# A change to a kernel

A Trainium2 kernel in raw Bass. Each change is traced through the code before it is run; then its result is given, and at the end why.

## The inputs

From the reference program:

~~~python
kernel_name = 'mk_cond_seq_d2_seqx_r2_972a48'
~~~

The reference program's inputs, by name, type and shape:

~~~text
x: float32 [8, 512, 512]
cond_256: float32 [8, 128]
L0_cond_attn_gamma_w: float32 [512, 128]
L0_cond_attn_beta_w: float32 [512, 128]
L0_cond_W_q: float32 [512, 512]
L0_cond_W_k: float32 [512, 512]
L0_cond_W_v: float32 [512, 512]
L0_cond_W_o: float32 [512, 512]
L0_cond_attn_alpha_w: float32 [512, 128]
L0_cond_ffn_gamma_w: float32 [512, 128]
L0_cond_ffn_beta_w: float32 [512, 128]
L0_cond_gate_w: float32 [2048, 512]
L0_cond_hidden_w: float32 [2048, 512]
L0_cond_out_w: float32 [512, 2048]
L0_cond_out_b: float32 [512]
L0_cond_ffn_alpha_w: float32 [512, 128]
L1_cond_norm_w: float32 [512, 128]
L1_cond_up_w: float32 [4096, 512]
L1_cond_down_w: float32 [512, 2048]
~~~

## The kernel

This version passes the check below. Parts that the changes do not touch are left out, as marked.

~~~python
import concourse.bass as bass
from concourse import mybir
from contextlib import ExitStack
B, L, D, HD, NH, DH, CD = 8, 512, 512, 2048, 16, 32, 128
KT = D // 128
JT = HD // 128
GR = NH // 4
UN = 16
# ... lines 9 to 17 stand in the diff
STACK = 12 * 16
JOBS_FIRST = (["Q0", "Q1", "V0", "V2"],
              ["K0", "K1", "V1", "V3"])
JOBS_TILE = (["Q0", "Q1", "Q2", "Q3", "V0", "V2", "O0", "O2"],
             ["K0", "R0", "K1", "R1", "K2", "R2", "K3", "R3", "V1", "V3", "O1", "O3"])
JOBS_LAST = (["Q0", "Q1", "O0", "O2"],
# ... lines 24 to 35 stand in the diff
    ctx = ExitStack()
    with ctx:
        base = (nc.sbuf_base + 63) // 64 * 64
        def place(name, shape, dt, at):
            return nc.alloc_sbuf_tensor_at(name, shape, dt, offset=base + at)
        def sem(name):
            return ctx.enter_context(nc.semaphore(name))
        KB = 1024
        W, H, X, SM = 0, 96 * KB, 144 * KB, 209664
        ident = place("ident", [128, 128], F, SM)
        ones = place("ones", [128, 128], F, SM + 512)
        mods = place("mods", [128, B, 8 * KT], F, SM + 1024)
        bo = place("bo", [128, KT], F, SM + 2048)
        wsum = place("wsum", [128, B], F, SM + 2112)
        negmax = place("negmax", [128, NU], F, SM + 2176)
        sums = place("sums", [128, 2, UN], F, SM + 2432)
        rec = place("rec", [128, UN], F, SM + 2560)
        amax = place("amax", [128, 2, KT], F, SM + 2624)
        ascale = place("ascale", [128, 2, KT], F, SM + 2656)
# ... lines 55 to 61 stand in the diff
        sq = place("sq", [128, 2, L], F, X + 40 * KB)
        ss = place("ss", [128, L], F, X + 44 * KB)
        rdiag = place("rdiag", [128, KT, 128], F, X + 46 * KB)
        wq = place("wq", [128, 2, 3, KT, D], R, W)
        QK = place("QK", [96, 2, 2, 4, L], R, W + 48 * KB)
        wo = place("wo", [128, 2, KT, D], R, W + 80 * KB)
        PT = place("PT", [128, 2, 4, 4, 128], F, H + 16 * KB)
        raw_qk = place("raw_qk", [128, 2, KT * D], F, H + 16 * KB)
        stage = place("stage", [128, 4, L], R, X)
        V = place("V", [128, 4, D], F, X + 8 * KB)
        P = place("P", [128, 4, L], F, X + 16 * KB)
        modraw = place("modraw", [128, MODS, D], F, X + 8 * KB)
        O = place("O", [128, 2, GR, L], R, X + 24 * KB)
        raw_vo = place("raw_vo", [128, 2, KT * D], F, X + 24 * KB)
# ... lines 76 to 79 left out
        up = place("up", [128, 2, 2, 2 * D], R, X)
        act = place("act", [128, 2, L], F, X + 32 * KB)
        ytmp = place("ytmp", [128, L], F, X + 56 * KB)
        rawB = place("rawB", [128, JT, 3 * D], F, W)
        dn = place("dn", [128, 2, 2, D], R, X + 16 * KB)
        hidden = place("hidden", [128, 2, 2, L], R, X + 24 * KB)
        prod = place("prod", [128, 2, L], F, X + 36 * KB)
        rawD2 = place("rawD2", [128, 2, D], F, X + 48 * KB)
        rawC = place("rawC", [128, JT, 2 * D], F, W)
# ... lines 89 to 91 left out
        wdq = place("wdq", [128, JT, D], BF, X + 16 * KB)
        q = place("q", [128, 4, L], BF, X + 36 * KB)
        diag = place("diag", [128, 2, KT, 128], F, X + 40 * KB)
        rawD = place("rawD", [128, 2, D], F, X + 56 * KB)
        fac = place("fac", [128, L], F, X + 58 * KB)
        bank = [ctx.enter_context(nc.psum_tensor(f"bank{i}", [128, 512], F)) for i in range(8)]
        S_BANK, T_BANK, PV_BANK, PJ_BANK = (0, 1, 2), (3, 4), 5, (6, 7)
        G_BANK, U_BANK, Y_BANK, C_BANK, N_BANK = 0, 1, (2, 3, 4, 5), 6, 7
        s_const = sem("s_const")
        s_modld = sem("s_modld")
        s_raw = [sem(f"s_raw{i}") for i in range(4)]
        s_xn = sem("s_xn")
        s_xr = sem("s_xr")
        s_store = sem("s_store")
        s_stk = [sem(f"s_stk{i}") for i in range(2)]
        s_wB = [sem(f"s_wB{i}") for i in range(2)]
        s_wC = [sem(f"s_wC{i}") for i in range(2)]
        s_d2 = sem("s_d2")
        s_dd = [sem(f"s_dd{i}") for i in range(2)]
# ... lines 111 to 118 stand in the diff
        s_xh = sem("s_xh")
        s_hi = sem("s_hi")
        s_lo = sem("s_lo")
        s_mod = sem("s_mod")
        s_modv = sem("s_modv")
        s_wh = sem("s_wh")
        s_wl = sem("s_wl")
        s_S = sem("s_S")
        s_nm = sem("s_nm")
        s_exp = sem("s_exp")
# ... lines 129 to 163 left out
        s_bf = sem("s_bf")
# ... lines 165 to 168 left out
        SCALE = (NH / D) ** 0.5
        EYE = ident[:, :].rearrange("p (o q) -> p o q", o=1).to_broadcast([128, KT, 128])
        def spread(v):
            return v.rearrange("p (c o) -> p c o", o=1).to_broadcast([128, KT, 128])
        def mod(b, which, kt):
            return mods[:, b, which * KT + kt:which * KT + kt + 1]
        def square(eng, T, kt, pool=False):
            if kt == 0:
                at_least(eng, s_xn, 16 * (T + 1))
            if kt >= 2:
                eng.wait_ge(s_ss, 3 * T + kt - 1)
            if pool:
                eng.tensor_tensor(sq[:, kt % 2], xn[:, kt], xn[:, kt], ALU.mult).then_inc(s_sq, 1)
            else:
                eng.activation(sq[:, kt % 2], xn[:, kt], ACT.Square).then_inc(s_sq, 1)
        def add_squares(dve, T, i):
            dve.wait_ge(s_sq, 4 * T + i + 2)
            if i == 0:
                dve.tensor_tensor(ss[:, :], sq[:, 0], sq[:, 1], ALU.add).then_inc(s_ss, 1)
            else:
                dve.wait_ge(s_ss, 3 * T + i)
                dve.tensor_tensor(ss[:, :], ss[:, :], sq[:, i - 1], ALU.add).then_inc(s_ss, 1)
        def norm_sum(pe, T, at):
            pe.wait_ge(s_ss, 3 * T + 3)
            for c in range(KT):
# ... lines 194 to 224 stand in the diff
            act_.wait_ge(s_nb, T + 1)
            act_.activation(ss[:, :], bank[at][:, :], ACT.Copy).then_inc(s_nr, 1)
        def norm_mul(dve, T, kt):
            dve.wait_ge(s_nr, T + 1)
            dve.tensor_tensor(xn[:, kt], xn[:, kt], ss[:, :], ALU.mult).then_inc(s_xm, 1)
        def norm_mod(act_, T, b, gamma, beta, kt):
            act_.wait_ge(s_xm, 4 * T + kt + 1)
            act_.activation(xn[:, kt], xn[:, kt], ACT.Identity, scale=mod(b, gamma, kt),
                            bias=mod(b, beta, kt)).then_inc(s_xh, 1)
        def norm_hi(act_, T, par, kt):
            act_.wait_ge(s_xh, 4 * T + kt + 1)
            act_.activation(h[:, par, 0, kt], xn[:, kt], ACT.Copy).then_inc(s_hi, 1)
        def norm_lo(dve, T, par, kt):
            dve.wait_ge(s_hi, 4 * T + kt + 1)
            dve.tensor_tensor(h[:, par, 1, kt], xn[:, kt], h[:, par, 0, kt],
                              ALU.subtract).then_inc(s_lo, 1)
        def h_ready(pe, T):
            pe.wait_ge(s_hi, 4 * T + 4)
            pe.wait_ge(s_lo, 4 * T + 4)
        def job(jobs, b, name):
            i = 0 if name in jobs[0] else 1
            k = jobs[i].index(name)
# ... lines 247 to 249 left out
        def bank_free(pe, jobs, b, name):
            i, before = job(jobs, b, name)
            at_least(pe, s_pjf[i], before)
            return bank[PJ_BANK[i]], s_pj[i]
        def job_done(eng, jobs, b, name):
            i, before = job(jobs, b, name)
            eng.wait_ge(s_pj[i], before + 1)
            return bank[PJ_BANK[i]], s_pjf[i]
        THREE = ((0, 0), (0, 1), (1, 0))
        def project_qk(pe, jobs, b, g, which, first, last):
            name = "QK"[which] + str(g % 4)
            i, _ = job(jobs, b, name)
            if first == 0:
# ... lines 263 to 270 stand in the diff
            i, _ = job(jobs, b, f"V{tt}")
            to = bank[PJ_BANK[i]]
            if first == 0:
                bank_free(pe, jobs, b, f"V{tt}")
            for k in range(first, last):
                kt, (a, c) = k // 3, THREE[k % 3]
                mm = pe.matmul(to[:, :], h[:, 0, a, kt, 128 * tt:128 * tt + 128], wq[:, c, 2, kt],
                               start=(k == 0), stop=(k == 11))
            if last == 12:
                mm.then_inc(s_pj[i], 1)
# ... lines 281 to 285 left out
        def stage_lo(dve, jobs, b, g, which, count):
            src, free = job_done(dve, jobs, b, "QK"[which] + str(g))
            dve.wait_ge(s_qh, count)
            dve.scalar_tensor_tensor(out=stage[:, 2 * which + 1], in0=src[:, :],
                                     scalar=SCALE if which == 0 else 1.0, in1=stage[:, 2 * which],
                                     op0=ALU.mult, op1=ALU.subtract).then_inc(free, 1)
# ... lines 292 to 297 left out
        def scores(pe, b, n):
# ... lines 299 to 303 left out
            pe.matmul(bank[S_BANK[n % 3]][:, :], QK[:, g % 2, 0, hh, 128 * qt:128 * qt + 128],
                      QK[:, g % 2, 1, hh], start=True, stop=True).then_inc(s_S, 1)
        def neg_max(dve, b, n):
            dve.wait_ge(s_S, NU * b + n + 1)
            dve.reduce_max(negmax[:, n:n + 1], bank[S_BANK[n % 3]][:, :], AX.X,
                           negate=True).then_inc(s_nm, 1)
        def probs(act_, b, n):
# ... lines 311 to 315 left out
            act_.activation(P[:, n % 4], bank[S_BANK[n % 3]][:, :], ACT.Exp, bias=negmax[:, n:n + 1],
                            accum_out=sums[:, n // UN % 2, n % UN:n % UN + 1]).then_inc(s_exp, 1)
        def transpose(pe, b, n):
            pe.wait_ge(s_exp, NU * b + n + 1)
            at_least(pe, (s_evA, s_evV)[n % 2], NU // 2 * b + n // 2)
            for kt in range(4):
                mm = pe.transpose(bank[T_BANK[n % 2]][:, 128 * kt:128 * kt + 128],
                                  P[:, n % 4, 128 * kt:128 * kt + 128], ident[:, :])
            mm.then_inc(s_T, 1)
        def evacuate(eng, b, n):
# ... lines 326 to 329 left out
            src = bank[T_BANK[n % 2]][:, :].rearrange("p (k q) -> p k q", k=4)
# ... lines 331 to 334 left out
        def values(pe, b, k, first=0, last=4):
# ... lines 336 to 344 left out
            for kt in range(first, last):
                for hh in range(4):
                    c = (4 * g + hh) * DH
                    mm = pe.matmul(bank[PV_BANK][32 * hh:32 * hh + 32, 128 * qt:128 * qt + 128],
                                   V[:, kt, c:c + DH], PT[:, k % 2, hh, kt],
                                   start=(kt == 0), stop=(kt == 3))
            if last == 4:
                mm.then_inc(s_PV, 1)
        def sums_to_features(pe, jobs, b, g):
            to, done = bank_free(pe, jobs, b, f"R{g}")
            pe.wait_ge(s_rb, GR * b + g + 1)
            for qt in range(4):
                mm = pe.transpose(to[:, 128 * qt:128 * qt + 128],
                                  Rb[:, qt].rearrange("p h d -> p (h d)"), ident[:, :])
            mm.then_inc(done, 1)
        def group_recip(dve, b, g):
            dve.wait_ge(s_exp, NU * b + UN * (g + 1))
            dve.reciprocal(rec[:, :], sums[:, g % 2]).then_inc(s_rec, 1)
# ... lines 363 to 366 left out
        def group_rx(act_, jobs, b, g):
            src, free = job_done(act_, jobs, b, f"R{g}")
            at_least(act_, s_of, GR * b + g)
            act_.activation(Rx[:, :], src[:, :], ACT.Copy).then_inc(free, 1)
        def group_norm(dve, jobs, b, g):
            i, before = job(jobs, b, f"R{g}")
            dve.wait_ge(s_pjf[i], before + 1)
            dve.wait_ge(s_PV, NU // 4 * b + 4 * (g + 1))
            dve.tensor_tensor(Of[:, :], bank[PV_BANK][:, :], Rx[:, :], ALU.mult).then_inc(s_of, 1)
# ... lines 376 to 382 left out
        def attn_out(pe, jobs, b, m):
# ... lines 384 to 387 left out
            for k in range(12):
                g, (a, c) = k // 3, THREE[k % 3]
                mm = pe.matmul(to[:, :], wo[:, a, g, 128 * m:128 * m + 128], O[:, c, g],
                               start=(k == 0), stop=(k == 11))
            mm.then_inc(done, 1)
        def v_read(act_, jobs, b, tt):
            src, free = job_done(act_, jobs, b, f"V{tt}")
            act_.activation(V[:, tt], src[:, :], ACT.Copy).then_inc(free, 1)
        def pe_A(pe, b, last):
            jobs = JOBS_LAST if last else JOBS_TILE
            for n in range(NU):
                g, u = n // UN, n % UN
                if n >= 3:
# ... lines 401 to 407 stand in the diff
                if n == N_SLOT:
                    pe.wait_ge(s_evV, NU // 2 * b + (n - LAG) // 2)
                    norm_sum(pe, b + 1, T_BANK[1])
                if n == ROWS_SLOT:
                    pe.wait_ge(s_evV, NU // 2 * b + (n - LAG) // 2)
                    norm_rows(pe, b + 1, T_BANK[1])
                first, end = VALUE_PARTS[n % 4]
                if n >= VLAG and first < end:
# ... lines 416 to 425 stand in the diff
                    if max(k, 12) < stop:
                        project_qk(pe, jobs, b, g, 1, max(k, 12) - 12, stop - 12)
            for n in range(NU - LAG, NU):
                transpose(pe, b, n)
                if n < NU - 1:
                    first, end = VALUE_PARTS[(n + LAG) % 4]
                    values(pe, b, NU // 4 - 2, first, end)
                if not last:
                    i = n - (NU - LAG)
                    project_v(pe, jobs, b, 0, 4 * i, 4 * i + 4)
# ... lines 436 to 443 left out
                    scores(pe, b + 1, m - 1)
        def act_A(act_, b, last):
            jobs = JOBS_LAST if last else JOBS_TILE
            nb, gamma, beta = (0, F_G, F_B) if last else (b + 1, A_G, A_B)
            def stage_k(g, which):
                act_.wait_ge(s_stk[(g + 1) % 2], STACK * (2 * b + (g + 1) // 2 + 1))
                stage_hi(act_, jobs, b, g, which)
            for n in range(NU):
                g, u = n // UN, n % UN
                if n >= 3:
# ... lines 454 to 461 stand in the diff
                    stage_k(g - 1, 1)
                if u == 4 and g > 0:
                    group_rx(act_, jobs, b, g - 1)
                if u == 8 and g > 0:
# ... lines 466 to 477 stand in the diff
            group_rx(act_, jobs, b, 3)
            if not last:
                act_.wait_ge(s_PV, NU // 4 * (b + 1))
                v_read(act_, jobs, b, 0)
            group_hi(act_, b, 3)
            if not last:
                for tt in range(1, 4):
                    v_read(act_, jobs, b, tt)
                for n in range(3):
                    probs(act_, b + 1, n)
        def dve_A(dve, b, last):
            jobs = JOBS_LAST if last else JOBS_TILE
            for n in range(NU):
# ... lines 491 to 493 left out
                if n >= LAG and (n - LAG) % 2 == 1:
                    evacuate(dve, b, n - LAG)
                if u == 0 and g > 0:
                    group_recip(dve, b, g - 1)
                if u == 1 and g > 0:
                    group_repeat(dve, b, g - 1)
                    if g - 1 < 2 or not last:
                        stage_lo(dve, jobs, b, g - 1, 1, 2 * (GR * b + g + 1) + 2)
                if u == 6 and g > 0:
                    group_norm(dve, jobs, b, g - 1)
                if u == 9 and g > 0:
# ... lines 505 to 514 stand in the diff
            group_recip(dve, b, 3)
            group_repeat(dve, b, 3)
            evacuate(dve, b, NU - 1)
            group_norm(dve, jobs, b, 3)
            group_lo(dve, b, 3)
            dve.wait_ge(s_xr, 16 * (b + 1))
            for m in range(KT):
                src, free = job_done(dve, jobs, b, f"O{m}")
                dve.scalar_tensor_tensor(out=xr[:, m], in0=src[:, :], scalar=mod(b, A_A, m),
# ... lines 524 to 536 stand in the diff
            sp.dma_start(flat(xr), x[b]).then_inc(s_xr, 16)
            for g in range(2 if last else GR):
                if g == 2:
                    sp.wait_ge(s_lo, 4 * (b + 2))
                    sp.dma_start(flat(xn), following).then_inc(s_xn, 16)
                i, before = job(jobs, b, f"K{g}")
                sp.wait_ge(s_pjf[i], before + 1)
                stack(sp, g)
            if last:
                sp.wait_ge(s_lo, 4 * (b + 2))
# ... lines 547 to 562 left out
        def split_up_hi(act_, s, j, p, raw, loaded):
            act_.wait_ge(loaded[p], 16 * (j // 2 + 1) if isinstance(j, int) else 8 * j + 16 - 8 * p)
            at_least(act_, s_U, s - 1)
            act_.activation(up[:, p, 0], raw[:, j, 0:2 * D], ACT.Copy).then_inc(s_uh, 1)
        def split_up_lo(dve, s, j, p, raw):
            dve.wait_ge(s_uh, s + 1)
            dve.tensor_tensor(up[:, p, 1], raw[:, j, 0:2 * D], up[:, p, 0],
                              ALU.subtract).then_inc(s_ul, 1)
        def up_product(pe, s, p, par, half, to, done):
            for k in range(12):
                kt, (a, c) = k // 3, THREE[k % 3]
                mm = pe.matmul(bank[to][:, :], up[:, p, a, D * half + 128 * kt:D * half + 128 * kt + 128],
                               h[:, par, c, kt], start=(k == 0), stop=(k == 11))
            mm.then_inc(done, 1)
# ... lines 577 to 584 left out
        def activate(act_, s, p, j0, func):
            act_.wait_ge(s_G, s + 1)
            at_least(act_, s_mul, s if j0 else s - 1)
            act_.activation(act[:, p], bank[G_BANK][:, :], func).then_inc(s_act, 1)
        def out_product(pe, s, p, first, last):
            for ready in (s_dh, s_dl, s_hh, s_hl):
                pe.wait_ge(ready, s + 1)
            for m in range(KT):
                for k, (a, c) in enumerate(THREE):
                    mm = pe.matmul(bank[Y_BANK[m]][:, :], dn[:, p, a, 128 * m:128 * m + 128],
                                   hidden[:, p, c], start=(first and k == 0), stop=(last and k == 2))
            mm.then_inc(s_O, 1)
        def pe_B_step(pe, s, p, par, j0=False, after0=False):
# ... lines 598 to 601 left out
        def act_B_step(act_, s, j, p, j0=False, nxt=None):
# ... lines 603 to 607 left out
            act_.activation(dn[:, p, 0], rawB[:, j, 2 * D:3 * D], ACT.Copy).then_inc(s_dh, 1)
            act_.wait_ge(s_mul, s + 1)
            act_.activation(hidden[:, p, 0], prod[:, p], ACT.Copy).then_inc(s_hh, 1)
        def dve_B_step(dve, s, j, p, nxt=None):
            raw, _, jn = nxt or (rawB, s_wB, j + 1)
            if raw is not None:
                split_up_lo(dve, s + 1, jn, 1 - p, raw)
            dve.wait_ge(s_act, s + 1)
            dve.wait_ge(s_U, s + 1)
            dve.tensor_tensor(prod[:, p], bank[U_BANK][:, :], act[:, p], ALU.mult).then_inc(s_mul, 1)
            dve.wait_ge(s_dh, s + 1)
            dve.tensor_tensor(dn[:, p, 1], rawB[:, j, 2 * D:3 * D], dn[:, p, 0],
                              ALU.subtract).then_inc(s_dl, 1)
            dve.wait_ge(s_hh, s + 1)
# ... lines 622 to 657 stand in the diff
            pe_B_step(pe, s, 0, par, j0=True)
            at_least(pe, s_y, KT * t)
            pe_B_step(pe, s + 1, 1, par, after0=True)
            with pe.Fori(1, 5) as jj:
                for p in range(2):
                    pe_B_step(pe, s + 2 * jj + p, p, par)
            for j in range(10, JT):
                pe_B_step(pe, s + j, j % 2, par)
                norm_pe(pe, T + 1, j)
            out_product(pe, s + JT - 1, 1, False, True)
        def act_B(act_, t, par, nxt, b_next, gamma, beta):
# ... lines 669 to 675 left out
            with act_.Fori(1, 5) as jj:
                for p in range(2):
                    act_B_step(act_, s + 2 * jj + p, 2 * jj + p, p)
            for j in range(10, JT):
                act_B_step(act_, s + j, j, j % 2, nxt=nxt if j == JT - 1 else None)
                norm_act(act_, T + 1, 1 - par, j, b_next, gamma, beta)
        def dve_B(dve, t, par, nxt):
            T, s = B + t, JT * t
            dve_B_step(dve, s, 0, 0)
            dve_B_step(dve, s + 1, 1, 1)
            with dve.Fori(1, 5) as jj:
                for p in range(2):
# ... lines 688 to 694 stand in the diff
                at_least(dve, s_xo, KT * t + m)
                dve.tensor_scalar(ytmp[:, :], bank[Y_BANK[m]][:, :], bo[:, m:m + 1], mod(t, F_A, m),
                                  ALU.add, ALU.mult).then_inc(s_y, 1)
                dve.wait_ge(s_y, KT * t + m + 1)
                dve.tensor_tensor(xr[:, m], xr[:, m], ytmp[:, :], ALU.add).then_inc(s_xo, 1)
        def sp_B(sp, t, following, first=False, last=False):
            T = B + t
            sp.wait_ge(s_store, 16 * T)
            if first:
                for j in range(8, JT):
# ... lines 705 to 713 left out
            sp.wait_ge(s_lo, 4 * (T + 2))
# ... lines 715 to 719 left out
        def down(pe, t, j, slot, first=False, last=False):
# ... lines 721 to 723 left out
            for m in range(KT):
                mm = pe.matmul(bank[Y_BANK[m]][:, :], wdq[:, j, 128 * m:128 * m + 128], q[:, slot],
                               start=first, stop=last)
            mm.then_inc(s_D, 1)
        def pe_C(pe, t, par, prev=True, cur=True, norm=True):
            T, s = 2 * B + t, JT * (B + t)
            if cur:
                h_ready(pe, T)
                gate_up(pe, s, 0, par)
                if not prev:
                    pe.wait_ge(s_ab, B)
                    pe.matmul(bank[C_BANK][:, 0:B], ones[:, :], wsum[:, :], start=True,
                              stop=True).then_inc(s_wm, 1)
            if prev:
                pe.wait_ge(s_am, JT * t)
                for c in range(4):
                    mm = pe.transpose(bank[N_BANK][:, 128 * c:128 * c + 128],
                                      mx[:, 1 - par, 128 * c:128 * c + 128], ident[:, :])
                mm.then_inc(s_mt, 1)
# ... lines 743 to 745 left out
            if prev:
                pe.wait_ge(s_sc, 6 * (t - 1) + 5)
                pe.matmul(bank[C_BANK][:, :], ones[:, :], diag[:, 0].rearrange("p c q -> p (c q)"),
                          start=True, stop=True).then_inc(s_bs, 1)
                pe.wait_ge(s_sc, 6 * (t - 1) + 6)
                pe.matmul(bank[N_BANK][:, :], ones[:, :], diag[:, 1].rearrange("p c q -> p (c q)"),
                          start=True, stop=True).then_inc(s_bf, 1)
            if cur:
                value_up(pe, s + 1, 1, par)
            if prev:
                down(pe, t - 1, 0, 0, first=True)
            def step(j, r):
                if cur:
                    gate_up(pe, s + j, r % 2, par)
                    value_up(pe, s + j, r % 2, par)
                if prev:
                    down(pe, t - 1, j - 1, (r - 1) % 4)
            with pe.Fori(0, 2) as i:
                for r in range(4):
                    step(4 * i + (2 + r), 2 + r)
# ... lines 766 to 772 stand in the diff
                down(pe, t - 1, JT - 1, 3, last=True)
        def act_C(act_, t, par, prev=True, cur=True, norm=True):
            T, s = 2 * B + t, JT * (B + t)
            def step(j, p, j0=False, end=False, jp=None):
                if not cur:
                    return
                if not end:
                    split_up_hi(act_, s + j + 1, j + 1, 1 - p, rawC, s_wC)
                elif norm:
                    split_up_hi(act_, s + j + 1, 0, 1 - p, rawC, s_wC)
# ... lines 783 to 788 left out
            if prev:
                act_.wait_ge(s_bf, t)
                act_.wait_ge(s_y, KT * (B + t - 1))
                act_.activation(fac[:, :], bank[N_BANK][:, :], ACT.Copy).then_inc(s_fc, 1)
            if cur:
                with act_.Fori(0, 2) as i:
                    for r in range(4):
                        step(4 * i + (2 + r), r % 2, jp=hid[:, 4 * i + r])
            for j in range(10, JT):
                step(j, j % 2, end=(j == JT - 1))
                if norm:
                    norm_act(act_, T + 1, 1 - par, j, t + 1, C_G, ZERO)
        def dve_C(dve, t, par, prev=True, cur=True, norm=True):
            T, s = 2 * B + t, JT * (B + t)
            def product(j, p, jp):
# ... lines 804 to 806 left out
                dve.tensor_tensor(to, bank[U_BANK][:, :], act[:, p], ALU.mult).then_inc(s_mul, 1)
# ... lines 808 to 814 left out
            def quantise(j, slot, src, reuse):
                dve.tensor_tensor(src, src, bank[C_BANK][:, :], ALU.mult).then_inc(s_qm, 1)
# ... lines 817 to 819 left out
                dve.tensor_scalar(q[:, slot], src, ROUND, -ROUND, ALU.add, ALU.add).then_inc(s_q, 1)
            def scales():
                n = 6 * (t - 1)
                dve.wait_ge(s_mt, t)
                dve.reduce_max(amax[:, 0], bank[N_BANK][:, :].rearrange("p (c f) -> p c f", c=KT),
# ... lines 825 to 828 left out
                dve.reciprocal(ascale[:, 0], amax[:, 1]).then_inc(s_sc, 1)
                dve.tensor_scalar(afac[:, :], amax[:, 1], wmean[:, 3:4], None, ALU.mult).then_inc(s_sc, 1)
                dve.wait_ge(s_sc, n + 4)
                dve.scalar_tensor_tensor(out=diag[:, 0], in0=EYE, scalar=127.0, in1=spread(ascale[:, 0]),
                                         op0=ALU.mult, op1=ALU.mult).then_inc(s_sc, 1)
                dve.tensor_tensor(diag[:, 1], EYE, spread(afac[:, :]), ALU.mult).then_inc(s_sc, 1)
            def weights_mean():
                dve.wait_ge(s_wm, 1)
                dve.reduce_sum(wmean[:, 0:1], bank[C_BANK][:, 0:B], AX.X).then_inc(s_wc, 1)
                dve.wait_ge(s_wc, 1)
                dve.tensor_scalar(wmean[:, 1:2], wmean[:, 0:1], 1.0 / (D * HD), 1e-5, ALU.mult,
                                  ALU.max).then_inc(s_wc, 1)
                dve.wait_ge(s_wc, 2)
                dve.reciprocal(wmean[:, 2:3], wmean[:, 1:2]).then_inc(s_wc, 1)
                dve.tensor_scalar(wmean[:, 3:4], wmean[:, 1:2], 1.0 / 127, None, ALU.mult).then_inc(s_wc, 1)
                dve.wait_ge(s_wc, 4)
            def weights_quantise(j, p):
                dve.wait_ge(s_dd[p], 16 * (j // 2 + 1) if isinstance(j, int) else 8 * j + 16 - 8 * p)
                w = rawD[:, p]
                dve.tensor_scalar(w, w, wmean[:, 2:3], -1.0, ALU.mult, ALU.max).then_inc(s_wq, 1)
                dve.wait_ge(s_wq, 3 * j + 1)
                dve.tensor_scalar(w, w, 1.0, ROUND, ALU.min, ALU.add).then_inc(s_wq, 1)
                dve.wait_ge(s_wq, 3 * j + 2)
                dve.tensor_scalar(wdq[:, j], w, -ROUND, None, ALU.add).then_inc(s_wq, 1)
            if cur:
                split_up_lo(dve, s + 1, 1, 1, rawC)
            if prev:
# ... lines 856 to 863 left out
            if prev:
# ... lines 865 to 870 left out
            if prev:
# ... lines 872 to 875 left out
            def step(j, r, jp=None, ahead=True, end=False):
                if cur:
                    if not end:
                        split_up_lo(dve, s + j + 1, j + 1, 1 - r % 2, rawC)
                    elif norm:
                        split_up_lo(dve, s + j + 1, 0, 1 - r % 2, rawC)
                    product(j, r % 2, jp)
                if prev and ahead:
                    quantise(j + 2, (r + 2) % 4, hid[:, j], True)
                if not prev:
                    weights_quantise(j, r % 2)
                if cur:
                    maximum(j, r % 2)
            with dve.Fori(0, 2) as i:
                for r in range(4):
# ... lines 891 to 898 stand in the diff
                dve.wait_ge(s_fc, t)
                for m in range(KT):
                    n = KT * (B + t - 1) + m + 1
                    dve.wait_ge(s_xo, n - 1)
                    dve.tensor_tensor(ytmp[:, :], bank[Y_BANK[m]][:, :], fac[:, :],
                                      ALU.mult).then_inc(s_y, 1)
                    dve.wait_ge(s_y, n)
                    dve.tensor_tensor(xr[:, m], xr[:, m], ytmp[:, :], ALU.add).then_inc(s_xo, 1)
        def sp_C(sp, t, prev=True, following=None):
            T = 2 * B + t
            if not prev:
# ... lines 910 to 917 left out
                sp.dma_start(flat(xr), x2[t - 1]).then_inc(s_xr, 16)
            if following is not None:
                sp.wait_ge(s_lo, 4 * (T + 2))
                sp.dma_start(flat(xn), following).then_inc(s_xn, 16)
            if prev:
                sp.wait_ge(s_xo, KT * (B + t))
                sp.dma_start(out[t - 1], flat(xr)).then_inc(s_store, 16)
        block_ = ctx.enter_context(nc.Block())
        @block_.gpsimd
        def _(pool):
# ... lines 928 to 939 stand in the diff
            sp.dma_start(raw_qk[:, 0], wA[0]).then_inc(s_raw[0], 16)
            sp.dma_start(condT[:, :], cond).then_inc(s_modld, 16)
            sp.dma_start(modraw[:, :, :], modw).then_inc(s_modld, 16)
            sp.dma_start(bo[:, :], outb).then_inc(s_modld, 16)
            sp.dma_start(raw_qk[:, 1], wA[1]).then_inc(s_raw[1], 16)
            sp.dma_start(raw_vo[:, 0], wA[2]).then_inc(s_raw[2], 16)
            sp.dma_start(raw_vo[:, 1], wA[3]).then_inc(s_raw[3], 16)
            sp.wait_ge(s_lo, 4)
            sp.dma_start(flat(xn), x[1]).then_inc(s_xn, 16)
            for g in range(2):
# ... lines 950 to 952 left out
            with sp.Fori(0, B - 2) as b:
# ... lines 954 to 956 left out
            sp_B(sp, 0, x1[2], first=True)
            with sp.Fori(1, B - 2) as t:
                sp_B(sp, t, x1[t + 2])
            sp_B(sp, B - 2, x2[0])
            sp_B(sp, B - 1, x2[1], last=True)
            sp_C(sp, 0, prev=False, following=x2[2])
            with sp.Fori(1, B - 2) as t:
                sp_C(sp, t, following=x2[t + 2])
            for t in range(B - 2, B + 1):
                sp_C(sp, t)
# ... lines 967 to 973 stand in the diff
                               modraw[:, m // KT, 128 * (m % KT):128 * (m % KT) + 128], condT[:, :],
                               start=True, stop=True)
            mm.then_inc(s_mod, 1)
            norm_sum(pe, 0, T_BANK[1])
            norm_rows(pe, 0, T_BANK[1])
            h_ready(pe, 0)
            pe.wait_ge(s_modv, 2)
            for g in range(2):
                for which in range(2):
                    pe.wait_ge(s_wh, which + 1)
# ... lines 984 to 986 left out
                    for k in range(12):
                        kt, (a, c) = k // 3, THREE[k % 3]
                        mm = pe.matmul(to[:, :], wq[:, a, which, kt, 128 * g:128 * g + 128],
                                       h[:, 0, c, kt], start=(k == 0), stop=(k == 11))
                    mm.then_inc(done, 1)
# ... lines 992 to 997 left out
            with pe.Fori(0, B - 1) as b:
                pe_A(pe, b, False)
            pe_A(pe, B - 1, True)
            with pe.Fori(0, B // 2) as i:
                for par in range(2):
                    pe_B(pe, 2 * i + par, par)
            pe_C(pe, 0, 0, prev=False)
            with pe.Fori(0, B // 2 - 1) as i:
                for par in (1, 0):
                    pe_C(pe, 2 * i + (2 - par), par)
            pe_C(pe, B - 1, 1, norm=False)
            pe_C(pe, B, 0, cur=False, norm=False)
        @block_.scalar
        def _(act_):
            act_.wait_ge(s_const, 3)
            square(act_, 0, 0)
            square(act_, 0, 1)
            square(act_, 0, 2)
            square(act_, 0, 3)
            def weights_hi(w):
                act_.wait_ge(s_raw[w], 16)
# ... lines 1019 to 1025 stand in the diff
            for kt in range(KT):
                norm_mod(act_, 0, 0, A_G, A_B, kt)
                norm_hi(act_, 0, 0, kt)
            for w in range(1, 4):
                weights_hi(w)
            for g in range(2):
                for which in range(2):
                    if g == 1:
                        act_.wait_ge(s_stk[0], STACK)
                    stage_hi(act_, JOBS_FIRST, 0, g, which)
            for tt in range(4):
# ... lines 1037 to 1039 left out
            with act_.Fori(0, B - 1) as b:
# ... lines 1041 to 1043 left out
            with act_.Fori(0, B // 2 - 1) as i:
# ... lines 1045 to 1048 left out
            act_C(act_, 0, 0, prev=False)
            with act_.Fori(0, B // 2 - 1) as i:
                for par in (1, 0):
                    act_C(act_, 2 * i + (2 - par), par)
            act_C(act_, B - 1, 1, norm=False)
            act_C(act_, B, 0, cur=False, norm=False)
        @block_.vector
        def _(dve):
            for i in range(3):
                add_squares(dve, 0, i)
            dve.wait_ge(s_mod, 1)
            src = bank[PJ_BANK[1]][:, 0:MODS * KT * B].rearrange("p (m b) -> p m b", b=B)
            to = mods[:, :, 0:MODS * KT].rearrange("p b m -> p m b")
            dve.tensor_copy(to[:, 0:C_G * KT], src[:, 0:C_G * KT]).then_inc(s_modv, 1)
            dve.tensor_scalar(to[:, C_G * KT:], src[:, C_G * KT:], 1.0, None, ALU.add).then_inc(s_modv, 1)
            dve.wait_ge(s_modv, 2)
            def weights_lo(w):
                dve.wait_ge(s_wh, w + 1)
                to = wq[:, 1, w] if w < 3 else wo[:, 1]
# ... lines 1068 to 1075 stand in the diff
            for kt in range(KT):
                norm_lo(dve, 0, 0, kt)
            for w in range(1, 4):
                weights_lo(w)
            for g in range(2):
                for which in range(2):
                    stage_lo(dve, JOBS_FIRST, 0, g, which, 2 * g + which + 1)
            for n in range(3):
                neg_max(dve, 0, n)
            with dve.Fori(0, B - 1) as b:
                dve_A(dve, b, False)
            dve_A(dve, B - 1, True)
            split_up_lo(dve, 0, 0, 0, rawB)
            with dve.Fori(0, B // 2 - 1) as i:
# ... lines 1090 to 1093 left out
            dve_C(dve, 0, 0, prev=False)
            with dve.Fori(0, B // 2 - 1) as i:
                for par in (1, 0):
                    dve_C(dve, 2 * i + (2 - par), par)
            dve_C(dve, B - 1, 1, norm=False)
            dve_C(dve, B, 0, cur=False, norm=False)
_INS = ["x", "wA", "wB", "wC", "wD", "modw", "cond", "outb"]
def kernel(**inputs):
# ... lines 1102 to 1106 left out
    def hidden_blocks(w):
        return w.T.reshape(KT, 128, JT, 128).transpose(2, 1, 0, 3).reshape(JT, 128, D)
    g = {k.replace("L0_cond_", "").replace("L1_cond_", "L1_"): np.asarray(v) for k, v in inputs.items()}
    arrays = {
        "x": g["x"].transpose(0, 2, 1).reshape(B, KT, 128, L).transpose(0, 2, 1, 3).reshape(B, 128, KT * L),
        "wA": np.stack([feature_rows(g[k], KT).reshape(128, KT * D) for k in ("W_q", "W_k", "W_v", "W_o")]),
        "wB": np.concatenate([hidden_blocks(g["gate_w"]), hidden_blocks(g["hidden_w"]),
                              g["out_w"].T.reshape(JT, 128, D)], axis=2),
        "wC": np.concatenate([hidden_blocks(g["L1_up_w"][HD:]), hidden_blocks(g["L1_up_w"][:HD])], axis=2),
        "wD": g["L1_down_w"].T.reshape(JT, 128, D),
# ... lines 1117 to 1125 left out
    out = nc.dram_tensor("out", (B, 128, KT * L), mybir.dt.float32, kind="ExternalOutput").ap()
    build(nc, *args, out)
    got = run_bass_kernel_spmd(nc, [arrays], core_ids=[0]).results[0]["out"]
    return got.reshape(B, 128, KT, L).transpose(0, 3, 2, 1).reshape(B, L, D)
~~~

## The check

Each version is built for the chip and then run in the instruction-level simulator with its race detector on. The run must end, and the outputs must be finite and agree with the reference within bounds. A version can fail by a data race, a semaphore race, a deadlock, NaN or inf, wrong values, a read of memory that it has not written, or a refusal by the build. The simulator fills memory that was never written with NaN and refuses most reads of bytes that still belong to an earlier tile.

## Change 1, to the kernel above

~~~diff
--- before.py
+++ after.py
@@ -9,9 +9,12 @@
 NU = GR * UN
 LAG = 3
 VLAG = LAG + 4
-N_SLOT = LAG + 10
-ROWS_SLOT = LAG + 16
+N_SLOT = LAG + 2
+ROWS_SLOT = LAG + 8
+MOD_SLOTS = (15, 17, 19, 21)
+HI_SLOTS = (27, 29, 31, 32)
 EPS = 1e-6
+RSQRT = float(0x5F3759DF)
 MODS = 7
 A_G, A_B, A_A, F_G, F_B, F_A, C_G, ZERO = range(8)
 ROUND = 1.5 * 2.0 ** 23
@@ -24,12 +27,11 @@
              ["K0", "R0", "K1", "R1", "R2", "R3", "O1", "O3"])
 VALUE_PARTS = ((1, 3), (3, 4), (4, 4), (0, 1))
 PROJECT = (0, 2, 3, 1)
-PROJECT_LATE = (1, 2, 3, 2)
 def at_least(eng, semaphore, value):
     if not (isinstance(value, int) and value <= 0):
         eng.wait_ge(semaphore, value)
 def build(nc, x, wA, wB, wC, wD, modw, cond, outb, out):
-    F, R, BF = mybir.dt.float32, mybir.dt.float32r, mybir.dt.bfloat16
+    F, R, BF, I = mybir.dt.float32, mybir.dt.float32r, mybir.dt.bfloat16, mybir.dt.int32
     ALU, ACT, AX = mybir.AluOpType, mybir.ActivationFunctionType, mybir.AxisListType
     x1 = nc.dram_tensor("x1", (B, 128, KT * L), F, kind="Internal").ap()
     x2 = nc.dram_tensor("x2", (B, 128, KT * L), F, kind="Internal").ap()
@@ -55,7 +57,8 @@
         afac = place("afac", [128, KT], F, SM + 2688)
         wmean = place("wmean", [128, 4], F, SM + 2720)
         eps = place("eps", [128, 1], F, SM + 2752)
-        nrm = place("nrm", [128, 5, KT], F, SM + 2784)
+        nrm = place("nrm", [128, 4, KT], F, SM + 2784)
+        three_halves = place("three_halves", [128, KT], F, SM + 2848)
         h = place("h", [128, 2, 2, KT, L], R, H)
         xn = place("xn", [128, KT, L], F, 128 * KB)
         xr = place("xr", [128, KT, L], F, 136 * KB)
@@ -111,8 +114,10 @@
         s_sq = sem("s_sq")
         s_ss = sem("s_ss")
         s_nps = sem("s_nps")
-        s_rt = sem("s_rt")
         s_rc = sem("s_rc")
+        s_nt = sem("s_nt")
+        s_rd = sem("s_rd")
+        s_hu = sem("s_hu")
         s_nb = sem("s_nb")
         s_nr = sem("s_nr")
         s_xm = sem("s_xm")
@@ -194,31 +199,34 @@
                 mm = pe.matmul(bank[at][:, c:c + 1], ss[:, 128 * c:128 * c + 128], ones[:, 0:1],
                                start=True, stop=True)
             mm.then_inc(s_nps, 1)
-        def norm_recip(dve, T, at, part):
-            n = 6 * T
-            ms, rt, r0, rr, r1 = (nrm[:, i] for i in range(5))
-            if part == 0:
-                dve.wait_ge(s_nps, T + 1)
-                dve.tensor_scalar(ms, bank[at][:, 0:KT], 1.0 / D, EPS, ALU.mult, ALU.add).then_inc(s_rc, 1)
-            elif part == 1:
-                dve.wait_ge(s_rt, T + 1)
-                dve.reciprocal(r0, rt).then_inc(s_rc, 1)
-                dve.wait_ge(s_rc, n + 2)
-                dve.tensor_tensor(rr, r0, r0, ALU.mult).then_inc(s_rc, 1)
-                dve.wait_ge(s_rc, n + 3)
-                dve.scalar_tensor_tensor(out=rr, in0=rr, scalar=-0.5, in1=ms, op0=ALU.mult,
-                                         op1=ALU.mult).then_inc(s_rc, 1)
-            else:
-                dve.wait_ge(s_rc, n + 4)
-                dve.scalar_tensor_tensor(out=r1, in0=rr, scalar=1.5, in1=r0, op0=ALU.add,
-                                         op1=ALU.mult).then_inc(s_rc, 1)
-                dve.wait_ge(s_rc, n + 5)
-                dve.tensor_tensor(rdiag[:, :, :], EYE, spread(r1), ALU.mult).then_inc(s_rc, 1)
-        def root(act_, T):
-            act_.wait_ge(s_rc, 6 * T + 1)
-            act_.activation(nrm[:, 1], nrm[:, 0], ACT.Sqrt).then_inc(s_rt, 1)
+        def norm_start(dve, T, at):
+            dve.wait_ge(s_nps, T + 1)
+            dve.tensor_scalar(nrm[:, 0], bank[at][:, 0:KT], 1.0 / D, EPS, ALU.mult, ALU.add).then_inc(s_rc, 1)
+            dve.wait_ge(s_rc, 4 * T + 1)
+            dve.tensor_scalar(nrm[:, 1].bitcast(I), nrm[:, 0].bitcast(I), 1, None,
+                              ALU.logical_shift_right).then_inc(s_rc, 1)
+            dve.wait_ge(s_rc, 4 * T + 2)
+            dve.tensor_scalar(nrm[:, 2].bitcast(I), nrm[:, 1].bitcast(I), -1.0, RSQRT, ALU.mult,
+                              ALU.add).then_inc(s_rc, 1)
+            dve.tensor_scalar(nrm[:, 3], nrm[:, 0], -0.5, None, ALU.mult).then_inc(s_rc, 1)
+        def norm_newton(pool, T):
+            c, r, half = nrm[:, 1], nrm[:, 2], nrm[:, 3]
+            pool.wait_ge(s_rc, 4 * T + 4)
+            for i in range(3):
+                n = 12 * T + 4 * i
+                if i:
+                    pool.wait_ge(s_nt, n)
+                pool.tensor_tensor(c, r, r, ALU.mult).then_inc(s_nt, 1)
+                pool.wait_ge(s_nt, n + 1)
+                pool.tensor_tensor(c, c, half, ALU.mult).then_inc(s_nt, 1)
+                pool.wait_ge(s_nt, n + 2)
+                pool.tensor_tensor(c, c, three_halves[:, :], ALU.add).then_inc(s_nt, 1)
+                pool.wait_ge(s_nt, n + 3)
+                pool.tensor_tensor(r, r, c, ALU.mult).then_inc(s_nt, 1)
+            pool.wait_ge(s_nt, 12 * T + 12)
+            pool.tensor_tensor(rdiag[:, :, :], EYE, spread(r), ALU.mult).then_inc(s_rd, 1)
         def norm_rows(pe, T, at):
-            pe.wait_ge(s_rc, 6 * T + 6)
+            pe.wait_ge(s_rd, T + 1)
             pe.matmul(bank[at][:, :], ones[:, :], rdiag[:, :, :].rearrange("p c q -> p (c q)"),
                       start=True, stop=True).then_inc(s_nb, 1)
         def norm_copy(act_, T, at):
@@ -263,8 +271,12 @@
                 bank_free(pe, jobs, b, name)
             for k in range(first, last):
                 kt, (a, c) = k // 3, THREE[k % 3]
+                if name == "Q2" and k % 3 == 0:
+                    pe.wait_ge(s_lo, 4 * (b + 1) + kt + 1)
                 mm = pe.matmul(bank[PJ_BANK[i]][:, :], wq[:, a, which, kt, 128 * FEATS[g]:128 * FEATS[g] + 128],
                                h[:, 0, c, kt], start=(k == 0), stop=(k == 11))
+                if name == "K1" and k % 3 == 2 and k < 11:
+                    mm.then_inc(s_hu, 1)
             if last == 12:
                 mm.then_inc(s_pj[i], 1)
         def project_v(pe, jobs, b, tt, first=0, last=12):
@@ -401,7 +413,7 @@
                     scores(pe, b, n)
                 if n >= LAG:
                     if n == N_SLOT + 1:
-                        pe.wait_ge(s_rc, 6 * (b + 1) + 1)
+                        pe.wait_ge(s_rc, 4 * (b + 1) + 1)
                     if n == ROWS_SLOT + 1:
                         pe.wait_ge(s_nr, b + 2)
                     transpose(pe, b, n - LAG)
@@ -416,10 +428,8 @@
                     values(pe, b, (n - VLAG) // 4, first, end)
                 if u == 3 and g > 0:
                     sums_to_features(pe, jobs, b, g - 1)
-                if g == 2 and u == 4 and not last:
-                    h_ready(pe, b + 1)
                 if g < 2 or not last:
-                    plan = (0,) * 4 + PROJECT_LATE * 3 if g == 2 else PROJECT * 4
+                    plan = PROJECT * 4
                     k, stop = sum(plan[:u]), sum(plan[:u + 1])
                     if k < min(stop, 12):
                         project_qk(pe, jobs, b, g, 0, k, min(stop, 12))
@@ -454,8 +464,6 @@
                     probs(act_, b, n)
                 if n >= LAG and (n - LAG) % 2 == 0:
                     evacuate(act_, b, n - LAG)
-                if n == N_SLOT + 1:
-                    root(act_, b + 1)
                 if n == ROWS_SLOT:
                     norm_copy(act_, b + 1, T_BANK[1])
                 if u == 0 and g > 0 and (g - 1 < 2 or not last):
@@ -466,12 +474,15 @@
                     group_hi(act_, b, g - 1)
                 if u == 11 and (g < 2 or not last):
                     stage_k(g, 0)
-                if g == 1 and 12 <= u:
-                    norm_mod(act_, b + 1, nb, gamma, beta, u - 12)
-                if g == 2 and u < 4:
-                    if u == 0:
+                if n in MOD_SLOTS:
+                    norm_mod(act_, b + 1, nb, gamma, beta, MOD_SLOTS.index(n))
+                if n in HI_SLOTS:
+                    kt = HI_SLOTS.index(n)
+                    if kt < 3:
+                        act_.wait_ge(s_hu, 3 * b + kt + 1)
+                    else:
                         job_done(act_, jobs, b, "K1")
-                    norm_hi(act_, b + 1, 0, u)
+                    norm_hi(act_, b + 1, 0, kt)
             if not last:
                 stage_k(3, 1)
             evacuate(act_, b, NU - 2)
@@ -505,10 +516,8 @@
                     group_lo(dve, b, g - 1)
                 if u == 12 and (g < 2 or not last):
                     stage_lo(dve, jobs, b, g, 0, 2 * (GR * b + g + 2) + 1)
-                if n in (N_SLOT, N_SLOT + 3, N_SLOT + 4):
-                    norm_recip(dve, b + 1, T_BANK[1], (N_SLOT, N_SLOT + 3, N_SLOT + 4).index(n))
-                if g == 2 and 1 <= u < 5:
-                    norm_lo(dve, b + 1, 0, u - 1)
+                if n == N_SLOT:
+                    norm_start(dve, b + 1, T_BANK[1])
             evacuate(dve, b, NU - 3)
             if not last:
                 stage_lo(dve, jobs, b, 3, 1, 2 * (GR * b + 5) + 2)
@@ -524,13 +533,16 @@
                                          in1=xr[:, m], op0=ALU.mult, op1=ALU.add).then_inc(free, 1)
                 if m > 0 and not last:
                     neg_max(dve, b + 1, m - 1)
-        def pool_A(pool, b):
+        def pool_norm(pool, T, par):
             for kt in range(KT):
-                square(pool, b + 1, kt, pool=True)
+                square(pool, T, kt, pool=True)
                 if kt > 0:
-                    add_squares(pool, b + 1, kt - 1)
+                    add_squares(pool, T, kt - 1)
+            norm_newton(pool, T)
             for kt in range(KT):
-                norm_mul(pool, b + 1, kt)
+                norm_mul(pool, T, kt)
+            for kt in range(KT):
+                norm_lo(pool, T, par, kt)
         def sp_A(sp, b, last, following):
             jobs = JOBS_LAST if last else JOBS_TILE
             at_least(sp, s_store, 16 * b)
@@ -622,36 +634,17 @@
             dve.tensor_tensor(hidden[:, p, 1], prod[:, p], hidden[:, p, 0],
                               ALU.subtract).then_inc(s_hl, 1)
         def norm_pe(pe, T, j):
+            if j == 10:
+                norm_sum(pe, T, N_BANK)
             if j == 11:
-                norm_sum(pe, T, N_BANK)
-            if j == 12:
                 norm_rows(pe, T, N_BANK)
         def norm_act(act_, T, par, j, b, gamma, beta):
-            if j in (10, 11):
-                square(act_, T, 2 * j - 20)
-                square(act_, T, 2 * j - 19)
-            if j == 11:
-                root(act_, T)
             if j == 12:
                 norm_copy(act_, T, N_BANK)
-            if j >= 13:
-                for kt in range((0, 1, 3)[j - 13], (1, 3, 4)[j - 13]):
+            if j in (13, 14):
+                for kt in (2 * j - 26, 2 * j - 25):
                     norm_mod(act_, T, b, gamma, beta, kt)
                     norm_hi(act_, T, par, kt)
-        def norm_dve(dve, T, par, j):
-            if j == 10:
-                add_squares(dve, T, 0)
-            if j == 11:
-                add_squares(dve, T, 1)
-                add_squares(dve, T, 2)
-                for part in range(3):
-                    norm_recip(dve, T, N_BANK, part)
-            if j in (12, 13):
-                norm_mul(dve, T, 2 * j - 24)
-                norm_mul(dve, T, 2 * j - 23)
-            if j >= 14:
-                for kt in (2 * j - 28, 2 * j - 27):
-                    norm_lo(dve, T, par, kt)
         def pe_B(pe, t, par):
             T, s = B + t, JT * t
             h_ready(pe, T)
@@ -688,7 +681,8 @@
                     dve_B_step(dve, s + 2 * jj + p, 2 * jj + p, p)
             for j in range(10, JT):
                 dve_B_step(dve, s + j, j, j % 2, nxt=nxt if j == JT - 1 else None)
-                norm_dve(dve, T + 1, 1 - par, j)
+                if j == 10:
+                    norm_start(dve, T + 1, N_BANK)
             dve.wait_ge(s_O, s + JT)
             dve.wait_ge(s_xr, 16 * (T + 1))
             for m in range(KT):
@@ -766,7 +760,7 @@
             for j in range(10, JT):
                 step(j, j)
                 if norm:
-                    if prev and j == 11:
+                    if prev and j == 10:
                         pe.wait_ge(s_fc, t)
                     norm_pe(pe, T + 1, j)
             if prev:
@@ -891,8 +885,8 @@
                     step(4 * i + (2 + r), 2 + r)
             for j in range(10, JT):
                 step(j, j, jp=j, ahead=(j < JT - 2), end=(j == JT - 1))
-                if norm:
-                    norm_dve(dve, T + 1, 1 - par, j)
+                if norm and j == 10:
+                    norm_start(dve, T + 1, N_BANK)
             if prev:
                 dve.wait_ge(s_D, JT * t)
                 dve.wait_ge(s_xr, 16 * T)
@@ -928,12 +922,18 @@
             pool.memset(ident[:, :], 0.0).then_inc(s_const, 1)
             pool.memset(ones[:, :], 1.0).then_inc(s_const, 1)
             pool.memset(eps[:, :], EPS).then_inc(s_const, 1)
+            pool.memset(three_halves[:, :], 1.5).then_inc(s_const, 1)
             pool.memset(mods[:, :, ZERO * KT:], 0.0).then_inc(s_const, 1)
-            pool.wait_ge(s_const, 4)
+            pool.wait_ge(s_const, 5)
             pool.affine_select(out=ident[:, :], in_=ident[:, :], compare_op=ALU.not_equal, fill=1.0,
                                base=0, pattern=[[-1, 128]], channel_multiplier=1).then_inc(s_const, 1)
-            with pool.Fori(0, B) as b:
-                pool_A(pool, b)
+            norm_newton(pool, 0)
+            with pool.Fori(1, B + 1) as T:
+                pool_norm(pool, T, 0)
+            with pool.Fori(0, B - 1) as i:
+                for par in (1, 0):
+                    pool_norm(pool, 2 * i + (B + 2 - par), par)
+            pool_norm(pool, 3 * B - 1, 1)
         @block_.sync
         def _(sp):
             sp.dma_start(flat(xn), x[0]).then_inc(s_xn, 16)
@@ -967,7 +967,7 @@
             sp.wait_ge(s_store, 16 * 3 * B)
         @block_.tensor
         def _(pe):
-            pe.wait_ge(s_const, 5)
+            pe.wait_ge(s_const, 6)
             pe.wait_ge(s_modld, 48)
             for m in range(MODS * KT):
                 mm = pe.matmul(bank[PJ_BANK[1]][:, B * m:B * m + B],
@@ -1019,7 +1019,6 @@
                 to = wq[:, 0, w] if w < 3 else wo[:, 0]
                 src = (raw_qk, raw_vo)[w // 2][:, w % 2].rearrange("p (k d) -> p k d", k=KT)
                 act_.activation(to, src, ACT.Copy).then_inc(s_wh, 1)
-            root(act_, 0)
             weights_hi(0)
             act_.wait_ge(s_modv, 2)
             norm_copy(act_, 0, T_BANK[1])
@@ -1068,8 +1067,7 @@
                 hi = wq[:, 0, w] if w < 3 else wo[:, 0]
                 src = (raw_qk, raw_vo)[w // 2][:, w % 2].rearrange("p (k d) -> p k d", k=KT)
                 dve.tensor_tensor(to, src, hi, ALU.subtract).then_inc(s_wl, 1)
-            for part in range(3):
-                norm_recip(dve, 0, T_BANK[1], part)
+            norm_start(dve, 0, T_BANK[1])
             weights_lo(0)
             for kt in range(KT):
                 norm_mul(dve, 0, kt)
~~~

### Trace

1. The hunks, in order.
- Slots: `N_SLOT` becomes 5 and `ROWS_SLOT` 11. `MOD_SLOTS`, `HI_SLOTS` and `RSQRT` are new.
- `PROJECT_LATE` goes and dtype `I` arrives.
- `nrm` shrinks to four rows (64 bytes at SM+2784). `three_halves` takes 16 bytes at SM+2848.
- `s_rt` goes; `s_nt`, `s_rd` and `s_hu` arrive.
- `norm_recip`/`root` become `norm_start` (DVE, reads PSUM) and `norm_newton` (Pool, writes `rdiag`). `norm_rows` waits on `s_rd`.
- `project_qk`: Q2 waits on `s_lo` per kt, and K1 increments `s_hu`.
- `pe_A`, `act_A`, `dve_A`: new slots, and `h_ready` is removed.
- `pool_norm` does squares, Newton, `norm_mul` and `norm_lo` for every T from 1 on (`xn`, `sq`, `ss`, `rdiag`, `h`).
- Phases B and C: `norm_pe` moves one j earlier, `norm_act` loses its squares, `norm_dve` is removed, and the `s_fc` wait moves to j 10.
- Pool prologue: one more memset, constants 5 and 6, Newton for T=0, then loops over T.
- Start of ACT and DVE: `root` is removed and `norm_start` added.

2. Space and constants. `nrm` ends at 2784+64=2848, where `three_halves` starts. It ends at 2864, exactly where the old five-row `nrm` ended. Pool issues five memsets, waits for 5, and only then runs `affine_select` and Newton, so `three_halves` is written before its first read. PE waits for 6. The semaphores grow by two.

3. `norm_start` operands. The shift runs on int32 in raw bits. The next op computes -x+0x5F3759DF in fp32. The Trainium skill (VectorE page) says integer arithmetic is exact only below 2^24, so low bits of about 2^-17 relative size may be lost. Three Newton steps remove that. `c = r*r*(-0.5 ms)+1.5; r*=c` is the right recurrence. Pool takes only SBUF operands, and the PSUM read stays on DVE.

4. Counts. `s_rc` rises by 4 per T: op 2 waits 4T+1, op 3 waits 4T+2, Pool waits 4T+4. `s_nt` rises by 12 per T: waits n+1, n+2, n+3, then n+4 at the next i, and 12T+12 before `rdiag`. Could DVE overwrite `nrm` for T+1 while Pool uses T? DVE first waits `s_nps` T+2, which needs `s_ss` from Pool squares of T+1. Those need an `xn` load issued after `s_lo` of T, so Pool has finished Newton T. Closed.

5. Phase A PSUM. At n=5 PE has just issued transpose 2 (bank 3), and `s_evV` 16*... + (5-3)//2 = 1 covers index 1 in bank 4. (The base is NU//2*b = 32b.) Transpose 3 at n=6 first waits `s_rc` 4(b+1)+1, the read of the sums. At n=11 the wait is 4, covering indices 1, 3, 5 and 7. Transpose 9 at n=12 waits `s_nr` b+2. Closed.

6. `h` reuse in phase A. `PROJECT*4` gives cumulative 0,2,5,6,6,8,11,12,12,14,17,18,18,20,23,24. K1's k=2 falls at n=26, k=5 at n=27, k=8 at n=30 and k=11 at n=31. ACT's `norm_hi` calls at 27, 29, 31 and 32 wait for those. Each tile gives three `s_hu` increments, matching 3b+kt+1. k%3==2 is the last use of its kt, so hi and lo of that kt are both free. Q2 starts at n=33 and waits `s_lo` for kt 0. Lo needs hi, hi needs K1 and `norm_mod`, and PE has already issued K1 and the `norm_rows` that `norm_mod` depends on. No cycle.

7. Pool parity. T=1..8 use par 0. The second loop gives 9 (par 1), 10 (par 0), ... 22 (par 0), then 23 (par 1). B step t uses T=8+t with par t%2, and C uses T=16+t likewise. These agree, and 24 norms in all are covered.

8. Where do Pool's squares fall in phases B and C? The old code did them at j 10 and 11 on ACT (`if j in (10, 11): square(act_, ...)`). Now Pool writes `sq[:, 0]` as soon as `at_least(eng, s_xn, 16 * (T + 1))` passes; kt 1 has no further wait. The load comes from `sp.wait_ge(s_lo, 4 * (T + 2))` followed by `sp.dma_start(flat(xn), following)` in the preceding step.
- `sq` is `[128, 2, L] F` at X+40 KB, 4096 bytes, so X+40..44 KB.
- Phase B: `act` is X+32..36, `prod` X+36..40, `ss` X+44..46, `rdiag` X+46..48, `rawD2` from X+48. None of these touches `sq`.
- Phase C: `diag = place("diag", [128, 2, KT, 128], F, X + 40 * KB)` is 2*4*128*4 = 4096 bytes: the same bytes as `sq`.

9. First trip with `diag`: `pe_C(2*0 + 1, 1)`, t=1, T=17. The squares in question are for T=18. `sp_C(sp, 0, following=x2[2])` waits `s_lo` 4*(16+2)=72, reached when T=17's lo is done late in step t=0, and then loads `xn`. Pool has finished T=17 and waits `s_xn` 16*19. Once the load lands, Pool writes `sq[:,0]` and `sq[:,1]`, adds, writes again for kt 2 and 3, and adds again.
In step t=1 DVE runs `scales()`: `dve.wait_ge(s_mt, t)`, then writes `diag[:, 0]` and `diag[:, 1]`, which PE reads in the `s_bs` and `s_bf` matmuls. `s_mt` comes from PE after `h_ready(pe, 17)`, which is `s_lo` 72, and `s_am`. So the squares and the `diag` writes both follow `s_lo` 72, on separate branches.

10. Is there an edge between the branches? Toward DVE: its first wait that depends on Pool's T=18 squares is `norm_start` at j 10, through `s_nps`, long after `diag`. PE's is `norm_sum` at j 10. Toward Pool: its waits are `s_xn`, `s_ss` and `s_sq`, none raised by the diag writes or the two matmuls. The old code had the edge because ACT reached j 10 only after copying the N bank behind `s_bf`, which follows both reads of `diag`. With the squares moved to Pool it is gone. Lines 825 to 828 and 856 to 875 are left out; the printed waits show no ordering.

11. Consequences. The 1 MiB `xn` load lands around the step boundary, so overlap is plausible. Either `diag` receives squares and spoils the broadcast scales, or `sq` receives diagonal data. The conflict repeats for t=1..6; at t=7 `norm=False`, and no new squares remain.

12. Remaining places. The `s_fc` wait at j 10 precedes `norm_sum` into the N bank, so the N bank is copied to `fac` first. `rdiag` lies above `diag`. The `h` writes by Pool follow `s_hi`, as the DVE ones did. No further fault.

13. Weighing. Phases A and B trace clean, with no deadlock found. The one fault is the unordered sharing of X+40..44 KB between Pool's `sq` and `diag` of DVE and PE in phase C. It holds on every schedule as a missing order, so the race detector should report it before any comparison of values. The forecast is a data race.

Verdict before the run: it fails with a data race (chance of passing: 6 in 100).

### Result

The version read memory that it had not written, or went out of bounds.

~~~text
RuntimeError: Attempt to read data for sbuf tensor sq_67 (id: 24) accessed memory that's potentially conflicting with
  - diag_99 (line 42, 
~~~

## Trying a fix

Steps 8 to 10 found it: the message reports a read of `sq_67` (id 24) meeting `diag_99`, both at X+40..44 KB; it is cut after "line 42,". The repair must make Pool's squares of T=18..23 wait for `s_bf` of step T-17, since that matmul is the last reader of `diag`.

~~~diff
--- before.py
+++ after.py
@@ -931,8 +931,12 @@
             with pool.Fori(1, B + 1) as T:
                 pool_norm(pool, T, 0)
-            with pool.Fori(0, B - 1) as i:
+            with pool.Fori(0, B // 2) as i:
                 for par in (1, 0):
                     pool_norm(pool, 2 * i + (B + 2 - par), par)
-            pool_norm(pool, 3 * B - 1, 1)
+            pool_norm(pool, 2 * B + 1, 1)
+            with pool.Fori(0, B // 2 - 1) as i:
+                for par in (0, 1):
+                    pool.wait_ge(s_bf, 2 * i + (par + 1))
+                    pool_norm(pool, 2 * i + (2 * B + 2 + par), par)
         @block_.sync
         def _(sp):
~~~

The loops give T=1..8, 9..16, 17 and 18..23 with unchanged parities, and the new waits ask for `s_bf` 1..6. PE raises each before `norm_sum` needs Pool, so no cycle arises. In the other direction, `diag` of step t is written after `s_mt`, which follows `h_ready` and so Pool's squares of that T. The remaining risk is a second fault hidden by the first, likely in values or in a left-out placement. Chance of passing: 84 in 100.

The patched version passed the check.

The run confirms that no refused read is left and that the values stay within bounds; the patched version was not run on a chip. The patch cures the fault. It gives up squaring T=18 to 23 before the `s_bf` matmul of their step. At t=8 `cur=False` skips `h_ready`, and no T=24 squares exist; that step's `diag` follows the squares of T=23 through the `h_ready` of t=7, earlier in PE's program order.

## Why change 1 failed

Two buffers laid over the same bytes and used by different engines need an order, by a wait or an explicit drain or a chain of these and program order, between the last use under one name and the first write under the other. The check's stated refusal of a read of another tile's bytes decides the case. Before the change, ACT's program order protected these lines: it squared at j 10 and 11, after the `fac` copy that waits for `s_bf`.

The wait on `s_bf` also covers the `s_bs` matmul, since the Trainium skill (TensorE page) says that matmuls complete in program order. A chip would be harmed when a write under one name falls between a write and a read under the other (not run). The printed code gives no order against that, and the sum of squares or the broadcast scales would then be wrong. Lines 825 to 828, 856 to 875 and 910 to 917 are left out; the refused read shows that they do not supply the order.

The trace in hindsight. Steps 8 to 10 reached the real cause, and the patched version, which adds only the missing order, passes. The miss is in step 13, which said the race detector "should report it before any comparison of values" and chose a data race. It assumed that any unordered pair is reported as a race.

Step 11 had already written the other case, "`sq` receives diagonal data". The two buffers are separate tensors laid over each other with `place`, and the stated check refuses a read of bytes that belong to another tile. Asking what the first `add_squares` after a `diag` write would read, under the name `sq`, would have put that refusal beside the race as a likely first report. The printed code alone does not fix which check fires first.

The recounted values hold: `s_lo` 72, `s_xn` 16*19, the `K1` slots 26, 27, 30 and 31, and T=18 to 23 for t=1 to 6.

To carry over. When work moves to another engine in a kernel that overlays named buffers at one offset, list the overlays of each scratch buffer it uses and find the wait, or the chain of waits and program order, that replaces the old engine's program order. If a write under one name can fall between a write and a read under the other, expect the ownership check as well as the race detector.
